# A change to a kernel

A Trainium2 kernel in raw Bass. Each change is traced through the code before it is run; then its result is given, and at the end why.

## The inputs

From the reference program:

~~~python
kernel_name = 'mk_gnn_ffn_d1_gnn_r8_ab3d14'
~~~

The reference program's inputs, by name, type and shape:

~~~text
x: float32 [12500, 256]
src: int32 [212500]
dst: int32 [212500]
L0_gnn_W: float32 [256, 256]
L0_gnn_att_src: float32 [4, 64]
L0_gnn_att_dst: float32 [4, 64]
L0_gnn_bias: float32 [256]
L0_gnn_ln_gamma: float32 [256]
L0_gnn_ln_beta: float32 [256]
L0_ffn_Wr: float32 [256, 8]
L0_ffn_br: float32 [8]
L0_ffn_W1: float32 [8, 256, 512]
L0_ffn_b1: float32 [8, 512]
L0_ffn_W2: float32 [8, 512, 256]
L0_ffn_b2: float32 [8, 256]
L0_ffn_gamma: float32 [256]
L0_ffn_beta: float32 [256]
~~~

## The kernel

This version passes the check below. Parts that the changes do not touch are left out, as marked.

~~~python
from contextlib import ExitStack
import math
import concourse.bass as bass
from concourse import mybir
F32 = mybir.dt.float32
BF16 = mybir.dt.bfloat16
I16 = mybir.dt.int16
I32 = mybir.dt.int32
U32 = mybir.dt.uint32
ALU = mybir.AluOpType
ACT = mybir.ActivationFunctionType
X = mybir.AxisListType.X
P = 128
TILES = 14
EARLY = 10
ACT_TILES = 4
# ... lines 17 to 24 left out
RING = 4
# ... lines 26 to 32 left out
GROUP = 512
# ... lines 34 to 43 left out
class At:
    def __init__(self, k, mul, off):
        self.k, self.mul, self.off = k, mul, off
    def number(self, lead=0):
        return self.k * self.mul + (self.off + lead)
    def slot(self, lead=0, ring=None):
        return (self.off + lead) % (ring or self.mul)
    def landed(self, dmas, lead=0, ring=None):
        ring = ring or self.mul
        return self.k * (16 * dmas * (self.mul // ring)) + 16 * dmas * ((self.off + lead) // ring + 1)
class Ticks:
    def __init__(self, sem, names, back):
        self.sem, self.names, self.back, self.at = sem, names.split(), back, 0
# ... lines 57 to 61 left out
    def value(self, name, at, lead=0):
        n = len(self.names)
        return at.k * (n * at.mul) + ((at.off + lead + self.back) * n + self.names.index(name) + 1)
    def wait(self, eng, name, at, lead=0):
        eng.wait_ge(self.sem, self.value(name, at, lead))
# ... lines 67 to 74 left out
        self.at = self.names.index(ahead[0]) if ahead else 0
# ... lines 76 to 82 left out
        self.at = n if then else 0
def build(nc, x, src_t, dst, W, att_src, att_dst, g_bias, g_gamma, g_beta, Wr, br, W1, b1, W2, b2,
          f_gamma, f_beta, out, N, E):
    D = x.shape[1]
    H, C = att_src.shape
    NE, _, F = W1.shape
    KD, KF = D // P, F // P
    chunks, STEPS, BLOCKS, GROUPS = sizes(N, E)
# ... lines 91 to 93 left out
    TW = AD + H
# ... lines 95 to 104 left out
    QB = GROUP // P
# ... lines 106 to 114 left out
    with ExitStack() as ctx:
        def sb(name, shape, dt=F32):
            return ctx.enter_context(nc.sbuf_tensor(name, shape, dt))
        def sem(name):
            return ctx.enter_context(nc.semaphore(name))
        bank = [ctx.enter_context(nc.psum_tensor(f"bank{i}", [P, 512], F32)) for i in range(8)]
# ... lines 121 to 129 left out
        ones = sb("ones", [P, P])
# ... lines 131 to 209 left out
        wr_sb = sb("wr_sb", [P, KD, NE])
        rt = sb("rt", [1, 16, NE])
        top_i = sb("top_i", [1, NE], U32)
        top_ii = sb("top_ii", [1, NE], I32)
        wtop = sb("wtop", [P, 2])
        b1_sb = sb("b1_sb", [P, 2, KF])
        b2_sb = sb("b2_sb", [P, 2, D])
        b2_w = sb("b2_w", [P, D])
        fst = sb("fst", [P, QB, 6])
        fmv = sb("fmv", [P, QB, 2])
        ft = sb("ft", [P, QB])
        fv = sb("fv", [P, QB])
        fh = sb("fh", [P, QB])
        fq = sb("fq", [P, QB])
        flat_msg = msg[:, :, :, :].rearrange("p a t c -> p (a t c)")
        flat_rows = rows[:, :, :, :].rearrange("p a t c -> p (a t c)")
        flat_oh = oh[:, :, :, :].rearrange("p a t n -> p (a t n)")
        def part(flat, at, *shape):
            names = "abcd"[:len(shape)]
            assert at + math.prod(shape) <= flat.shape[1]
            return flat[:, at:at + math.prod(shape)].rearrange(
                f"p ({' '.join(names)}) -> p {' '.join(names)}", **dict(zip(names, shape)))
        n_in, n_row, n_xT = PAIR_RING * 2 * D, PAIR_RING * 2 * TW, 4 * KD * P
        x_in = part(flat_msg, 0, PAIR_RING, 2, D)
        row_out = part(flat_msg, n_in, PAIR_RING, 2, TW)
        xT = part(flat_msg, n_in + n_row, 2, 2, KD, P)
        w_att = part(flat_msg, n_in + n_row + n_xT, KD, 2, D)
        hT = part(flat_msg, 0, 2 * KF, GROUP)
        fxn = part(flat_msg, 2 * TILES * HC1 - 3 * QB * D, 3, QB, D)
        assert 2 * TILES * HC1 - 3 * QB * D >= max(TILES * HC1, 2 * KF * GROUP)
        slot_size, n_w = TILES * TW, 2 * KD * F
        EP = chunks * TILES
        wide = flat_rows[:, 0:EP].bitcast(I32)
        x_idx = flat_oh[:, 0:chunks * TILES].bitcast(I32)
        assert 2 * EP <= GATHERS * TW
        x_parts = [slice(i, min(i + X_BATCH, chunks)) for i in range(0, chunks, X_BATCH)]
        x_ring = X_SLOT * (RING - 1) // X_BATCH
        slot_parts = X_SLOT // X_BATCH
# ... lines 248 to 262 stand in the diff
        s_x = [sem(f"s_x{i}") for i in range(PAIR_RING)]
        s_tab = [sem(f"s_tab{i}") for i in range(PAIR_RING)]
        s_pad = sem("s_pad")
        s_sched = sem("s_sched")
        s_wide = sem("s_wide")
        s_narrow = sem("s_narrow")
# ... lines 269 to 272 left out
        s_win = [sem(f"s_win{i}") for i in range(RING)]
        s_xidx = sem("s_xidx")
        s_xrow = [sem(f"s_xrow{i}") for i in range(x_ring)]
        s_xsrc = [sem(f"s_xsrc{i}") for i in range(x_ring)]
        s_xrest = sem("s_xrest")
        s_xe = [sem(f"s_xe{i}") for i in range(2)]
# ... lines 279 to 285 stand in the diff
        s_stored = sem("s_stored")
        s_const = sem("s_const")
        s_pool = sem("s_pool")
        s_setup = sem("s_setup")
        s_once = sem("s_once")
        s_exp = sem("s_exp")
# ... lines 292 to 294 left out
        s_sp_held = sem("s_sp_held")
# ... lines 296 to 299 left out
        MSGS = [f"msg{i}" for i in range((TILES - ACT_TILES) // 2)]
        dve2 = Ticks(sem("dve2"), """
# ... lines 302 to 306 left out
        act2 = Ticks(sem("act2"), """oh_b* we we_act carry msgs0 ln2 y2 asrc^ msgs rexp acc carried nT oh* xrow xT wself selfm ln1 y1 xln xrstd""", 6)
        pe2 = Ticks(sem("pe2"), "nodemax* agg lT^ nT xrow xT lastT^ turned^ expand* carry half", 6)
        fin = At(0, 1, 0)
# ... lines 310 to 312 left out
        HID = [f"h{i}" for i in range(2 * KF)]
        def each(name, n=4):
            return " ".join(f"{name}_{i}" for i in range(n))
# ... lines 316 to 323 left out
        psX = [bank[i][:, :].rearrange("p (b k n) -> p b k n", b=2, k=KD) for i in (0, 1)]
        psH = [bank[i][:, 0:D + 2 * H] for i in (2, 3, 6, 7)]
        psW = bank[4][:, 0:D + 2 * H]
        psS = bank[5]
        psT, psR, psM = bank[0][0:SR, 0:P], bank[0][:, P:P + SR], bank[0][:, P + SR:P + 4 * SR]
        psO = [bank[i][:, :].bitcast(BF16)[:, 0:TILES // 2 * P] for i in (1, 2)]
        psE = bank[3][:, 0:3 * 2 * H * TILES]
        psA = bank[4][:, 0:HC1]
        psC = bank[5][0:1, 0:AW]
        psXT = [bank[5][:, 320:320 + P], bank[6][:, 328:328 + P]]
        psXR = bank[6][:, 64:64 + D + H]
        psV = bank[6][:, 0:TILES * H].rearrange("p (t h) -> p t h", h=H)
        psN = bank[7][:, 0:KD * (P + 1)].rearrange("p (k n) -> p k n", k=KD)
        psU = [bank[i][:, :] for i in range(PF)]
        psAl, psGa = [u[:, 0:HG] for u in psU], [u[:, HG:] for u in psU]
        psBe = [bank[i][:, :].rearrange("p (m n) -> p m n", m=2) for i in (4, 5)]
        psY = [bank[i][:, :].rearrange("p (q d) -> p q d", d=D) for i in (6, 7)]
        N_ATT = 3
        N_WX = N_ATT + 1
        N_LOWS = N_WX + 10
        N_DIAG = N_LOWS + 1 + 2 * 9 + 4
# ... lines 345 to 354 stand in the diff
        block = ctx.enter_context(nc.Block())
        def row(v):
            return v.rearrange("(a d) -> a d", a=1)
        def head_cols(ap):
            return ap.rearrange("p (h c) -> p h c", h=H)
        def over(ap, n):
            return ap.unsqueeze(len(ap.shape)).to_broadcast([*ap.shape, n])
        def hold(eng, counted, at=None):
            if at is None or not isinstance(at.k, int):
                eng.sem_inc(counted, 1)
        def four(k, step):
            for j in range(RING):
                step(At(k, RING, j + 1), -2, 5)
        def far_rounds(eng, total, step, long=False, left=0):
            end = left * RING + 3
            with eng.If(total > SURE * RING + 3):
                with eng.Fori(SURE - left, (STEPS - 3) // RING - left, WALK) as far:
                    with eng.If(far * RING + end < total):
                        with nc.Fori(far, far + WALK, engines=[eng.engine], hint_back_edge=long) as k:
# ... lines 374 to 376 left out
        def walk(eng, total, step, long=False, **final):
            early = eng.value_load(tot_i[0:1, 1:2], min_val=(SURE - 1) * RING + 3, max_val=STEPS - RING)
            for j in range(-4, 1):
                step(At(0, RING, j), -j, 5)
            for n in range(1, (SURE - 1) * RING + 1):
                step(At(0, RING, n), -2, 5)
            far_rounds(eng, total, step, long, left=1)
            for j in range(RING):
                step(At(early // RING, RING, j + 1), -2, 5, **(final if j == RING - 1 else {}))
        def among(lo, hi):
            return [lo <= lag <= hi for lag in (-2, -1, 0, 1, 2, 3, 4, 5)]
        def behind(total):
            return [At(total // RING, RING, j) for j in (1, 2, 3)]
        def each_pair(begin, end):
            return [At(p // PAIR_RING, PAIR_RING, p % PAIR_RING) for p in range(begin, end)]
        def pair_ahead(c):
            return (c - X_AHEAD) * PAIRS // chunks
        def stage(c):
            c = (c + x_turn * X_BATCH) % (x_ring * X_BATCH)
            return (c // X_SLOT + 1) * slot_size + c % X_SLOT * D
        def parts_of(slot):
            return [len(x_parts) - x_ring + (slot - 1) * slot_parts + j for j in range(slot_parts)]
        def x_rows_out(part):
            return (x_src.rearrange("(q i) d -> q (i d)", i=chunks)[:, part.start * D:part.stop * D],
                    flat_rows[:, bass.ds(stage(part.start), (part.stop - part.start) * D)])
# ... lines 402 to 411 left out
        def steps_to_run(eng):
            eng.wait_ge(s_setup, N_SETUP)
            return eng.value_load(tot_i[0:1, 0:1], min_val=SURE * RING + 3, max_val=STEPS)
        @block.sync
        def _(sp):
            sp.dma_start(wx[:, :, 0:D], W.rearrange("(k p) n -> p k n", p=P)).then_inc(s_w, 16)
            def load_pair(at, lead):
                sp.dma_start(x_in[:, at.slot(lead), :, :],
                             x[bass.ds(at.number(lead) * PAIR, PAIR), :].rearrange("(p b) d -> p b d", b=2))\
                  .then_inc(s_x[at.slot(lead)], 16)
            for b in range(3):
                load_pair(At(0, PAIR_RING, 0), b)
            sp.wait_ge(s_setup, 1)
# ... lines 425 to 427 left out
            for i, v in enumerate((g_bias, g_gamma, g_beta)):
                sp.dma_start(g_aff[:, i, :], row(v).to_broadcast([P, D])).then_inc(s_aff, 16)
            sp.dma_start(wr_sb[:, :, :], Wr.rearrange("(k p) e -> p k e", p=P)).then_inc(s_fwr, 16)
            sp.dma_start(rt[:, 0, :], row(br)).then_inc(s_fwr, 16)
            def store_pair(at, lead):
                p1_act.wait(sp, "lg1", at, lead)
                hold(sp, s_sp_held, at)
                sp.dma_start(table[bass.ds(at.number(lead) * PAIR, PAIR), :].rearrange("(p b) c -> p b c", b=2),
                             row_out[:, at.slot(lead), :, :]).then_inc(s_tab[at.slot(lead)], 16)
            def store_x(i):
                landed = sum(p.stop - p.start for p in x_parts[i % x_ring:i + 1:x_ring])
                sp.wait_ge(s_xrow[i % x_ring], 16 * landed)
                hold(sp, s_sp_held)
                sp.dma_start(*x_rows_out(x_parts[i])).then_inc(s_xsrc[i % x_ring], 16)
            def pair(at, more, stores=True):
                if more:
                    p1_pe.wait(sp, "T*", at, -2)
                    hold(sp, s_sp_held, at)
                    p1_dve.wait(sp, "stats*", at, -2)
                    hold(sp, s_sp_held, at)
# ... lines 448 to 464 left out
            def load_edges(at):
                slot = at.slot(1)
                c = entry(1, at, 5, chunks - 1)
                sp.dma_start(idx[slot][:, :], src_t[bass.ds(c * P, P), :]).then_inc(s_idx[slot], 16)
            def load_dst(slot, c):
                sp.dma_start(dst_s[:, slot, :], dst16.rearrange("(t o e) -> t o e", o=1, e=P)
                             [bass.ds(c * TILES, TILES), :, :].to_broadcast([TILES, R5, P])).then_inc(s_dst[slot], 16)
                sp.dma_start(dst_b[:, slot, :], dst16.rearrange("(a e) -> a e", e=CHUNK)
                             [bass.ds(c, 1), :].to_broadcast([P, CHUNK])).then_inc(s_dst[slot], 16)
            def load_window(at, lead):
                slot = at.slot(lead)
                w = entry(0, at, lead, N)
                sp.dma_start(tab_w[:, slot, :], table[bass.ds(w, P), :]).then_inc(s_win[slot], 16)
                sp.dma_start(x_w[:, slot, :], x[bass.ds(w, P), :]).then_inc(s_win[slot], 16)
            def store_xn(at, slot):
                w = entry(0, at, 0, N)
                sp.dma_start(xn_rows[bass.ds(w, P), :], xn[:, slot, :]).then_inc(s_xn, 16)
                sp.dma_start(xn_cols[:, :, bass.ds(w, P)].rearrange("k p n -> p k n"), xn_t[:, slot, :, :])\
                  .then_inc(s_xn, 16)
            def load_x(slot, c):
                sp.dma_start(xe[:, slot, :], x_src[bass.ds(c * P, P), :]).then_inc(s_xe[slot], 16)
            def step(at, lo, hi):
                before, prev, own, ahead, far, to_row, to_turn, to_load = among(lo, hi)
                if to_load:
                    dve2.wait(sp, "xstat", at, -1)
                    hold(sp, s_sp_held, at)
                    pe2.wait(sp, "xT", at, -1)
                    hold(sp, s_sp_held, at)
                    load_x(at.slot(5, 2), entry(1, at, 5, chunks - 1))
                if ahead:
                    sp.wait_ge(s_rows[at.slot(1)], rows_landed(at, 1))
                    hold(sp, s_sp_held, at)
                    load_edges(at)
                if far:
                    dve2.wait(sp, "ohT^", at)
                    hold(sp, s_sp_held, at)
                    load_dst(at.slot(0, 2), entry(1, at, 4, chunks - 1))
                if prev:
                    sp.wait_ge(s_mid, at.k * (16 * RING) + 16 * (at.off + 1))
                    hold(sp, s_sp_held, at)
                if prev:
                    dve2.wait(sp, "xmid", at)
                    hold(sp, s_sp_held, at)
                    w = entry(0, at, -1, N)
                    sp.dma_start(x_mid[bass.ds(w, P), :], x_o[:, at.slot(-1, 2), 0:D]).then_inc(s_mid, 16)
                    if ahead:
                        load_window(at, 3)
                if before:
                    sp.wait_ge(s_xn, at.k * (32 * RING) + 32 * (at.off + 1))
                    hold(sp, s_sp_held, at)
                    dve2.wait(sp, "xn", at)
                    hold(sp, s_sp_held, at)
                    act2.wait(sp, "nT", at)
                    hold(sp, s_sp_held, at)
                    store_xn(At(at.k, at.mul, at.off - 2), at.slot(0, 2))
# ... lines 520 to 527 left out
            hold(sp, s_sp_held)
# ... lines 529 to 531 left out
            for j in range(RING):
                pairs(IDX_AT[j], IDX_AT[j + 1])
                c = sp.value_load(step_tab[0:1, 1, TAB_LEAD + j:TAB_LEAD + j + 1], min_val=0, max_val=chunks - 1)
                sp.dma_start(idx[j][:, :], src_t[bass.ds(c * P, P), :]).then_inc(s_idx[j], 16)
# ... lines 536 to 539 left out
            for i, p in enumerate(x_parts):
# ... lines 541 to 543 left out
            hold(sp, s_sp_held)
            for j in range(2):
                load_dst(j, sp.value_load(step_tab[0:1, 1, TAB_LEAD + j:TAB_LEAD + j + 1], min_val=0, max_val=chunks - 1))
            x_left(sp, range(len(x_parts) - x_ring, len(x_parts)))
            load_x(0, sp.value_load(step_tab[0:1, 1, TAB_LEAD:TAB_LEAD + 1], min_val=0, max_val=chunks - 1))
# ... lines 549 to 551 left out
            def loop_step(at, lo, hi):
                step(at, lo, hi)
                if lo >= 1:
                    load_window(At(0, RING, 0), RING - lo)
                if lo == 1:
                    for i, v in enumerate((f_gamma, f_beta)):
# ... lines 558 to 561 left out
                    for r, n in col_pads:
                        sp.dma_start(xn_cols[:, :, r:r + n].rearrange("k p n -> p k n"),
                                     zeros[:, 0:n].unsqueeze(1).to_broadcast([P, KD, n])).then_inc(s_pad, 16)
                if lo == 0:
                    sp.wait_ge(s_pad, 16 * (2 * len(pads) + len(col_pads)))
                    hold(sp, s_sp_held, at)
            walk(sp, total, loop_step)
            ahead_of_last, last, over_last = behind(total)
            step(ahead_of_last, -2, 0)
            def load_rows(at, lead, to, rows_of):
                sp.dma_start(to[:, at.slot(lead), :, :],
                             rows_of[bass.ds(at.number(lead) * GROUP, GROUP), :].rearrange("(q p) d -> p q d", p=P))\
                  .then_inc(s_fx[at.slot(lead)], 16)
            def load_cols(at, lead):
                sp.dma_start(fxT[:, at.slot(lead), :, :],
                             xn_cols[:, :, bass.ds(at.number(lead) * GROUP, GROUP)].rearrange("k p n -> p k n"))\
# ... lines 578 to 580 left out
                load_rows(at, lead, fxn, xn_rows)
                load_rows(at, lead, fx, x_mid)
            dve2.wait(sp, MSGS[-1], last, -2)
            hold(sp, s_sp_held)
            act2.wait(sp, "msgs", last, -2)
            hold(sp, s_sp_held)
# ... lines 587 to 592 stand in the diff
                load_cols(At(0, 3, 0), g)
                load_rows(At(0, 3, 0), g, fxn, xn_rows)
            step(over_last, -2, -1)
            fin_act.wait(sp, "nT", fin)
            hold(sp, s_sp_held)
            sp.wait_ge(s_xn, (total + 2) * 32)
            hold(sp, s_sp_held)
            store_xn(last, 0)
            for slot in range(RING):
                for sem_, n in ((s_idx, (total + (RING - 1 + RING - 1 - slot)) // RING * 16),
                                (s_win, (total + (1 + RING - 1 - slot)) // RING * 32)):
                    sp.wait_ge(sem_[slot], n)
                    hold(sp, s_sp_held)
            for slot in range(2):
                sp.wait_ge(s_dst[slot], (total + (1 + 2 - slot)) // 2 * 32)
                hold(sp, s_sp_held)
                sp.wait_ge(s_xe[slot], (total + (RING - slot)) // 2 * 16)
                hold(sp, s_sp_held)
# ... lines 611 to 620 stand in the diff
                sp.dma_start(w2_sb[:, i, :, :],
                             W2[bass.ds(e, 1), :, :].rearrange("o (k p) f -> p (o k) f", p=P)).then_inc(s_fw2, 16)
                sp.dma_start(b2_sb[:, i, :], b2[bass.ds(e, 1), :].to_broadcast([P, D])).then_inc(s_fw2, 16)
            sp.wait_ge(s_mid, (total + 2) * 16)
            hold(sp, s_sp_held)
            sp.wait_ge(s_xn, (total + 3) * 32)
            hold(sp, s_sp_held)
            sp3.credit(sp)
            with sp.Fori(0, (GROUPS - 1) // 6) as k:
                for j in range(6):
                    at3, at2 = At(k * 2, 3, j), At(k * 3, 2, j)
                    dve3.wait(sp, "out", at2, -1)
                    hold(sp, s_sp_held)
                    load_group(at3, 2)
                    dve3.wait(sp, "out", at2)
                    hold(sp, s_sp_held)
                    sp.dma_start(out[bass.ds(at2.number() * GROUP, GROUP), :].rearrange("(q p) d -> p q d", p=P),
                                 fo[:, at2.slot(), :, :]).then_inc(s_stored, 16)
                    sp.wait_ge(s_stored, at2.k * 32 + 16 * (j + 1))
                    hold(sp, s_sp_held)
                    sp3.skip(sp, ["stored"], at2)
            last = At(0, 2, GROUPS - 1)
            dve3.wait(sp, "out", last)
            hold(sp, s_sp_held)
            tail = [(r, min(P, N - r)) for r in range((GROUPS - 1) * GROUP, N, P)]
            for q, (r, n) in enumerate(tail):
                sp.dma_start(out[r:r + n, :], fo[0:n, last.slot(), q, :]).then_inc(s_stored, 16)
            sp.wait_ge(s_stored, 16 * (GROUPS - 1 + len(tail)))
            for j in range(3):
                sp.wait_ge(s_fx[j], 48 * len([g for g in range(GROUPS + 1) if g % 3 == j]))
        @block.gpsimd
        def _(pool):
            pool.iota(iota_col[:, :], [[0, 1]], base=0, channel_multiplier=1,
                      allow_small_or_imprecise_dtypes=True).then_inc(s_const, 1)
            pool.memset(ones[:, :], 1.0).then_inc(s_const, 1)
# ... lines 656 to 662 left out
            def gather_x(c):
# ... lines 664 to 669 left out
                pool.indirect_dma_start(flat_rows[:, bass.ds(stage(c), D)], None, x,
                                        bass.IndirectOffsetOnAxis(ap=x_idx[:, c * TILES + GATHERS:(c + 1) * TILES], axis=0),
# ... lines 672 to 682 left out
            def gather(at, lo, hi, repeated=False, cell=0, tiles=GATHERS):
# ... lines 684 to 691 left out
                if not first_row:
                    act2.wait(pool, "msgs", at, -3)
                    hold(pool, s_granted, at)
                    dve2.wait(pool, MSGS[-1], at, -3)
# ... lines 696 to 703 left out
                for t in range(GATHERS):
# ... lines 705 to 709 left out
                    if t < tiles:
                        n = LAST_ROWS if tiles < GATHERS and t == tiles - 1 else P
                        pool.indirect_dma_start(rows[0:n, slot, t, :], None, table,
                                                bass.IndirectOffsetOnAxis(ap=idx[slot][0:n, t:t + 1], axis=0),
                                                bounds_check=None, oob_is_err=False).then_inc(s_rows[slot], 16)
            for n in range(-4, SURE * RING + 1):
                gather(At(0, RING, n), -n if n < 1 else -2, 5)
# ... lines 717 to 720 left out
            pool.wait_ge(s_once, 4)
            for g in range(GROUPS - 1):
                at, at3 = At(0, 2, g), At(0, 3, g)
                b11, b21 = [fxT[:, at3.slot(), k, 0:HG] for k in range(KD)]
                b12, b22 = [fxT[:, at3.slot(), k, HG:] for k in range(KD)]
                pool.wait_ge(s_fx[at3.slot()], at3.landed(3))
# ... lines 727 to 734 left out
        def _(pe):
# ... lines 736 to 750 left out
            pe.wait_ge(s_setup, N_ATT)
            for k in range(KD):
                mm = pe.matmul(psW[:, D:], ones[:, :], wx[:, k, D:], start=(k == 0), stop=(k == KD - 1))
            mm.then_inc(s_once, 1)
            pe.wait_ge(s_setup, N_WX)
# ... lines 756 to 771 left out
            pe.wait_ge(s_setup, N_LOWS)
            pe.matmul(psS[:, 0:256], ones[0:1, :], lows[0:1, 1, :], start=True, stop=True)
            pe.matmul(psS[:, 256:512], ones[0:1, :], lows[0:1, 2, :], start=True, stop=True).then_inc(s_once, 1)
            pairs(SCHED_AT[0], SCHED_AT[1])
            pe.wait_ge(s_setup, N_DIAG)
# ... lines 777 to 780 left out
            mm.then_inc(s_once, 1)
# ... lines 782 to 789 left out
            def step(at, lo, hi, late=True, before_carry=0):
                s, q = at.slot(0, 2), at.slot(-1, 2)
                before, prev, own, ahead, far, to_row, to_turn, to_load = among(lo, hi)
                def sums(tiles, of, lead):
                    for t in tiles:
                        if t == TILES - ACT_TILES:
                            act2.wait(pe, "msgs0", at, lead)
                        elif t == TILES - ACT_TILES // 2:
                            act2.wait(pe, "msgs", at, lead)
                        elif t % 2 == 0 and t // 2 < len(MSGS):
                            dve2.wait(pe, MSGS[t // 2], at, lead)
                        mm = pe.matmul(psA, oh[:, of, t, :], msg[:, of, t, :], start=(t == 0), stop=(t == TILES - 1))
                    return mm
                if ahead:
                    dve2.wait(pe, "LAST_LO*", at)
# ... lines 805 to 824 left out
                if before:
                    dve2.wait(pe, "xn", at)
                    dve2.wait(pe, "zsum", at, -1)
# ... lines 828 to 833 left out
                if to_row:
                    dve2.wait(pe, MSGS[-1], at)
# ... lines 836 to 841 left out
                if to_turn:
                    pe.wait_ge(s_xe[at.slot(4, 2)], at.landed(1, 4, 2))
                    dve2.wait(pe, MSGS[-1], at)
# ... lines 845 to 851 left out
                if far:
                    dve2.wait(pe, "LASTMAX^", at)
                    pe2.mark("lastT^", pe.matmul(psR, lastmax[:, :], ident[0:SR, 0:SR], start=True, stop=True))
                    dve2.wait(pe, "ohT^", at)
# ... lines 856 to 862 left out
                if ahead:
                    dve2.wait(pe, "LO*", at)
# ... lines 865 to 873 left out
                if prev:
                    dve2.wait(pe, "merged3", at)
# ... lines 876 to 880 left out
                if own:
                    act2.wait(pe, "acc", at)
                    pe2.mark("half", sums(range(before_carry, EARLY), s, 0))
                else:
                    pe2.skip(pe, ["half"], at)
            walk(pe, total, step)
            ahead_of_last, last, over_last = behind(total)
            step(ahead_of_last, -2, 1)
# ... lines 889 to 895 stand in the diff
                    return w1_sb[:, e, k, (2 * h + i) * P:(2 * h + i + 1) * P]
                def combo(c, m):
                    e, h = divmod(m, KF // 2)
# ... lines 899 to 905 stand in the diff
                    if m % 2:
                        pe3.mark(f"P2_{m // 2}", mm)
                pool3.wait(pe, "T4", at)
                pe.wait_ge(s_setup, N_COMBOS)
                for m in range(PF):
                    act3.wait(pe, f"p1_{m}", at)
                    pe3.mark(f"P5_{m}", pe.matmul(psGa[m], combo(0, m), fx_c[:, 0, :], start=False, stop=True,
                                                  skip_group_check=True))
                for m in range(PF):
                    act3.wait(pe, f"p5_{m}", at)
                    pe3.mark(f"P6_{m}", pe.matmul(psAl[m], combo(1, m), fx_c[:, 1, :], start=False, stop=True,
                                                  skip_group_check=True))
                for m in range(PF):
                    act3.wait(pe, f"u2_{m}", at)
                    pe3.mark(f"P7_{m}", pe.matmul(psAl[m], combo(2, m), fx_c[:, 2, :], start=False, stop=True,
                                                  skip_group_check=True))
                for m in range(PF):
                    dve4.wait(pe, f"c22_{m}", at)
                    pe3.mark(f"P4_{m}", pe.matmul(psAl[m], block_of(1, 1, m), fx_c[:, 3, :], start=False, stop=True,
                                                  skip_group_check=True))
                for m in range(PF):
# ... lines 927 to 932 stand in the diff
                    for f in range(2 * KF):
                        e, fk = divmod(f, KF)
                        if q == QB // 2 and f % 2 == 0:
                            act3.wait(pe, f"c12_{f // 2}", at)
                        mm = pe.matmul(psY[q // 2][:, q % 2, :], hT[:, f, q * P:(q + 1) * P], w2_sb[:, e, fk, :],
                                       start=(f == 0), stop=(f == 2 * KF - 1))
                pe3.mark("out", mm)
            def last_group(at, at3):
                n = QL * P
                pe.wait_ge(s_fx[at3.slot()], at3.landed(3))
                for f in range(2 * KF):
                    e, fk = divmod(f, KF)
# ... lines 945 to 947 left out
                    for k in range(KD):
                        mm = pe.matmul(psU[f % len(psU)][:, 0:n], w1_sb[:, e, k, fk * P:(fk + 1) * P],
                                       fxT[:, at3.slot(), k, 0:n], start=(k == 0), stop=(k == KD - 1))
                    fin_pe3.mark(HID[f], mm)
                dve3.wait(pe, "res", at, -1)
                for q in range(QL):
                    for f in range(2 * KF):
                        e, fk = divmod(f, KF)
                        if q == 0:
                            fin_act3.wait(pe, HID[f], fin)
                        mm = pe.matmul(psY[q // 2][:, q % 2, :], hT[:, f, q * P:(q + 1) * P], w2_sb[:, e, fk, :],
                                       start=(f == 0), stop=(f == 2 * KF - 1))
                fin_pe3.mark("out", mm)
            fin_dve.wait(pe, "xn", fin)
            dve2.wait(pe, "zsum", over_last)
            for k in range(KD):
                mm = pe.matmul(psN[:, k, :], xn[:, 0, k * P:(k + 1) * P], turn_by[:, 2, :], start=True, stop=True)
            mm.then_inc(s_once, 1)
            pe.wait_ge(s_setup, N_MEAN)
            pe.wait_ge(s_fwr, 64)
# ... lines 968 to 977 stand in the diff
        @block.scalar
        def _(act):
            x_lists = src_t[0:chunks * P, :].rearrange("(q i) t -> q (i t)", i=chunks)
            act.dma_start(x_idx[:, 0:X_FIRST * TILES], x_lists[:, 0:X_FIRST * TILES]).then_inc(s_xidx, 16)
            for i, v in enumerate((att_src, att_dst)):
# ... lines 983 to 1010 left out
            pair_rstd(At(0, PAIR_RING, 0), 0)
# ... lines 1012 to 1017 left out
            def step(at, lo, hi, late=True, missing=0):
                s, q = at.slot(0, 2), at.slot(-1, 2)
                before, prev, own, ahead, far, to_row, to_turn, to_load = among(lo, hi)
                def copy_one_hots(to):
                    half = TILES // 2
                    for i in range(2):
                        ins = act.activation(to[:, i * half:(i + 1) * half, :],
# ... lines 1025 to 1040 left out
                if own:
                    dve2.wait(act, "DMIN", at)
# ... lines 1043 to 1056 left out
                if before:
                    dve2.wait(act, "mv_m", at)
# ... lines 1059 to 1075 left out
                if prev:
                    dve2.wait(act, "r_d", at)
                    act2.mark("rexp", act.activation(r_f[:, :], r_d[:, :], ACT.Exp))
                    pe2.wait(act, "agg", at)
                    dve2.wait(act, "biased3", at, -1)
# ... lines 1081 to 1116 left out
                if own:
                    dve2.wait(act, "self_d", at)
# ... lines 1119 to 1127 left out
                if prev:
                    dve2.wait(act, "mv", at)
# ... lines 1130 to 1134 left out
                if to_turn:
                    dve2.wait(act, "xvar", at)
# ... lines 1137 to 1142 left out
            ahead_of_last, last, over_last = behind(total)
# ... lines 1144 to 1150 left out
            act.wait_ge(s_setup, N_MEAN)
# ... lines 1152 to 1154 left out
            for n in N_EXP:
                act.wait_ge(s_setup, n)
                act.activation(rt[:, 13, :], rt[:, 14, :], ACT.Exp).then_inc(s_exp, 1)
            act3.credit(act)
            def group(at):
                def bias(i, m):
                    e, h = divmod(m, KF // 2)
                    return b1_sb[:, e, 2 * h + i:2 * h + i + 1]
                for m in range(PF):
                    pe3.wait(act, f"P1_{m}", at)
                    act3.mark(f"p1_{m}", act.activation(hT[:, 2 * m, 0:HG], psAl[m], ACT.Copy))
                for m in range(PF):
                    pe3.wait(act, f"P5_{m}", at)
                    act3.mark(f"p5_{m}", act.activation(hT[:, 2 * m + 1, HG:], psGa[m], ACT.Copy))
                for m in range(PF):
                    pe3.wait(act, f"P6_{m}", at)
                    act3.mark(f"u2_{m}", act.activation(hT[:, 2 * m, HG:], psAl[m], ACT.Copy))
                for m in range(PF):
                    if m % 2 == 0:
                        dve4.wait(act, f"c11_{m // 2}", at)
                    act3.mark(f"c11_{m}", act.activation(hT[:, 2 * m, 0:HG], hT[:, 2 * m, 0:HG], ACT.Gelu, bias=bias(0, m)))
                for m in range(PF):
                    pe3.wait(act, f"P4_{m}", at)
                    act3.mark(f"c21_{m}", act.activation(hT[:, 2 * m + 1, 0:HG], psAl[m], ACT.Gelu, bias=bias(1, m)))
                for m in range(PF):
                    dve4.wait(act, f"c22_{m}", at)
                    act3.mark(f"c22_{m}", act.activation(hT[:, 2 * m + 1, HG:], hT[:, 2 * m + 1, HG:], ACT.Gelu, bias=bias(1, m)))
                for m in range(PF):
                    dve4.wait(act, f"c12_{m}", at)
                    act3.mark(f"c12_{m}", act.activation(hT[:, 2 * m, HG:], hT[:, 2 * m, HG:], ACT.Gelu, bias=bias(0, m)))
# ... lines 1185 to 1196 left out
        def _(dve):
            done = [0]
            def link(ins):
                done[0] += 1
                ins.then_inc(s_setup, 1)
                dve.wait_ge(s_setup, done[0])
# ... lines 1203 to 1238 left out
            dve.wait_ge(s_once, 1)
# ... lines 1240 to 1266 left out
            dve.wait_ge(s_once, 2)
# ... lines 1268 to 1300 left out
            dve.wait_ge(s_once, 3)
# ... lines 1302 to 1313 left out
            def step(at, lo, hi):
# ... lines 1315 to 1322 left out
                def done(name):
                    if name not in left_out:
                        dve2.wait(dve, name, at)
# ... lines 1326 to 1362 left out
                pr, part = psR.rearrange("p (t r) -> p t r", r=R5), [last_p[:, :, i, :] for i in range(3)]
# ... lines 1364 to 1382 left out
                mark(own, "D", lambda: dve.tensor_tensor(le[:, :, :], ze[:, :, :], edge_v[:, :, H:], ALU.subtract))
# ... lines 1384 to 1530 left out
            ahead_of_last, last, over_last = behind(total)
# ... lines 1532 to 1560 left out
            def halves(at):
# ... lines 1562 to 1566 left out
                for m in range(PF):
                    pe3.wait(dve, f"P7_{m}", at)
                    dve4.mark(f"c22_{m}", dve.tensor_tensor(hT[:, 2 * m + 1, HG:], psAl[m], hT[:, 2 * m + 1, HG:], ALU.add))
                for m in range(PF):
                    pe3.wait(dve, f"P3_{m}", at)
                    dve4.mark(f"c12_{m}", dve.tensor_tensor(hT[:, 2 * m, HG:], psGa[m], hT[:, 2 * m, HG:], ALU.add))
            def summed(at, at3, n_q, out):
                y = fo[:, at.slot(), 0:n_q, :]
                out()
                sp3.wait(dve, "stored", at, -2)
                for i in range(0, n_q, 2):
                    n = min(2, n_q - i)
                    ins = dve.tensor_tensor(y[:, i:i + n, :], psY[i // 2][:, 0:n, :], fxn[:, at3.slot(), i:i + n, :], ALU.add)
                dve3.mark("res", ins)
            def finished(at, at3, n_q):
                y = fo[:, at.slot(), 0:n_q, :]
# ... lines 1583 to 1585 left out
                dve3.mark("b2", dve.tensor_tensor(y, y, b2_w[:, :].unsqueeze(1).to_broadcast([P, n_q, D]), ALU.add))
# ... lines 1587 to 1589 left out
                for q in range(n_q):
                    ins = dve.scalar_tensor_tensor(out=y[:, q, :], in0=y[:, q, :], scalar=fmv[:, q, 0:1],
                                                   in1=f_aff[:, 0, :], op0=ALU.subtract, op1=ALU.mult)
# ... lines 1593 to 1599 left out
                dve3.mark("out", dve.tensor_tensor(y, y, fx[:, at3.slot(), 0:n_q, :], ALU.add))
# ... lines 1601 to 1603 left out
            dve2.wait(dve, "xmid", over_last)
# ... lines 1605 to 1611 left out
            fin_dve.mark("xn", dve.tensor_scalar(xn[:, 0, :], x_o[:, 0, 0:D], x_o[:, 0, D:D + 1], ln2[:, 3:4],
                                                 ALU.subtract, ALU.mult))
            dve.wait_ge(s_once, 4)
            link(dve.tensor_tensor(zcol[:, :], zcol[:, :], psN[:, :, P], ALU.add))
            assert done[0] == N_MEAN
            dve.wait_ge(s_once, 5)
            link(dve.scalar_tensor_tensor(out=rt[:, 1, :], in0=bank[4][0:1, 0:NE], scalar=1.0 / N, in1=rt[:, 0, :],
                                          op0=ALU.mult, op1=ALU.add))
            exps = [0]
            def softmax(src, to):
                link(dve.tensor_reduce(rt[:, 15, 0:1], rt[:, src, :], X, ALU.max))
                link(dve.tensor_scalar(rt[:, 14, :], rt[:, src, :], rt[:, 15, 0:1], None, ALU.subtract))
                assert done[0] == N_EXP[exps[0]]
                exps[0] += 1
                dve.wait_ge(s_exp, exps[0])
                link(dve.tensor_reduce(rt[:, 15, 1:2], rt[:, 13, :], X, ALU.add))
                link(dve.reciprocal(rt[:, 15, 2:3], rt[:, 15, 1:2]))
                link(dve.tensor_scalar(rt[:, to, :], rt[:, 13, :], rt[:, 15, 2:3], None, ALU.mult))
            softmax(1, 2)
            capacity = float(math.ceil(N * CAPACITY_FACTOR / NE))
            link(dve.tensor_scalar(rt[:, 3, :], rt[:, 2, :], float(N), 1e-30, ALU.mult, ALU.max))
            link(dve.reciprocal(rt[:, 4, :], rt[:, 3, :]))
            link(dve.tensor_scalar(rt[:, 5, :], rt[:, 4, :], capacity, 1.0, ALU.mult, ALU.min))
            link(dve.tensor_tensor(rt[:, 6, :], rt[:, 5, :], rt[:, 2, :], ALU.mult))
            link(dve.max(rt[:, 8, :], rt[:, 6, :]))
# ... lines 1637 to 1642 stand in the diff
            assert done[0] == N_EXP[exps[0]]
            dve.wait_ge(s_exp, exps[0] + 1)
            link(dve.tensor_reduce(rt[:, 15, 1:2], rt[:, 13, 0:2], X, ALU.add))
            link(dve.reciprocal(rt[:, 15, 2:3], rt[:, 15, 1:2]))
# ... lines 1647 to 1663 stand in the diff
                link(dve.tensor_scalar(flat, flat, wtop[:, i:i + 1], None, ALU.mult))
            link(dve.tensor_scalar(b2_w[:, :], b2_sb[:, 0, :], wtop[:, 0:1], None, ALU.mult))
            link(dve.scalar_tensor_tensor(out=b2_w[:, :], in0=b2_sb[:, 1, :], scalar=wtop[:, 1:2], in1=b2_w[:, :],
                                          op0=ALU.mult, op1=ALU.add))
            assert done[0] == N_EXPERT
            def groups(g, n_q=QB):
                return At(0, 2, g), At(0, 3, g), n_q
            for g in range(GROUPS - 1):
                at = At(0, 2, g)
# ... lines 1673 to 1677 left out
            whole, short = groups(GROUPS - 2), groups(GROUPS - 1, QL)
# ... lines 1679 to 1682 left out
def kernel(**inputs):
# ... lines 1684 to 1686 left out
    N, E = inputs["x"].shape[0], inputs["src"].shape[0]
    chunks, _, blocks, _ = sizes(N, E)
# ... lines 1689 to 1711 left out
~~~

## The check

Each version is built for the chip and then run in the instruction-level simulator with its race detector on. The run must end, and the outputs must be finite and agree with the reference within bounds. A version can fail by a data race, a semaphore race, a deadlock, NaN or inf, wrong values, a read of memory that it has not written, or a refusal by the build. The simulator fills memory that was never written with NaN and refuses most reads of bytes that still belong to an earlier tile. The race detector takes semaphore waits and drains, with what follows from them, as order. Queue order serves between TensorE's matmuls and transposes, except in the row-tile case below; on another engine it does not order a compute instruction's write after an earlier compute instruction's read, whatever the distance. It also counts as data races, when nothing orders them, two engines on one PSUM bank and 32-partition quadrant, reads included; two matmuls from different row tiles of one tiling mode into one bank and quadrant; and two Pool instructions in which different Q7 cores both read or both write the same 16 partitions, the cores being counted from each operand's start partition. A wait on an engine's compute instruction covers its earlier compute instructions. Most reads of SBUF or PSUM bytes last written under another tensor's name are refused, padding included.

## Change 1, to the kernel above

~~~diff
--- before.py
+++ after.py
@@ -248,15 +248,17 @@
         x_turn = -len(x_parts) % x_ring
         narrow = flat_rows[:, EP:2 * EP].bitcast(I16)[:, 0:EP]
         fx = part(flat_rows, 0, 3, QB, D)
-        w1_sb = part(flat_rows, slot_size, 2, KD, F)
-        w2_sb = part(flat_rows, slot_size + n_w, 2, KF, D)
-        fo = part(flat_rows, slot_size + 2 * n_w, 2, QB, D)
-        fxT = part(flat_rows, 3 * slot_size, 3, KD, GROUP)
+        n_all = NE * KD * F
+        w1_all = part(flat_rows, 3 * QB * D, NE, KD, F)
+        fxT = part(flat_rows, RING * slot_size - 3 * KD * GROUP, 3, KD, GROUP)
+        w1_sb = sb("w1_sb", [P, 2, KD, F])
+        w2_sb = sb("w2_sb", [P, 2, KF, D])
+        fo = sb("fo", [P, 2, QB, D])
         HG, PF = GROUP // 2, KF
         assert KD == 2 and KF % 2 == 0 and PF == 4
         w1_c = part(flat_oh, 0, 4, 2, KF // 2, P)
         fx_c = part(flat_oh, 4 * KF * P, 4, HG)
-        assert 3 * QB * D <= slot_size and slot_size + 2 * n_w + 2 * QB * D <= 3 * slot_size
+        assert 3 * QB * D + n_all <= RING * slot_size - 3 * KD * GROUP
         s_w = sem("s_w")
         s_att = sem("s_att")
         s_aff = sem("s_aff")
@@ -279,7 +281,7 @@
         s_mid = sem("s_mid")
         s_xn = sem("s_xn")
         s_fwr = sem("s_fwr")
-        s_fw1 = [[sem(f"s_fw1_{i}_{half}") for half in range(2)] for i in range(2)]
+        s_fw1 = sem("s_fw1")
         s_fb1 = sem("s_fb1")
         s_fw2 = sem("s_fw2")
         s_fx = [sem(f"s_fx{i}") for i in range(3)]
@@ -345,10 +347,11 @@
         N_SETUP = N_DIAG + 2
         N_MEAN = N_SETUP + 2 + 1
         N_PICKED = N_MEAN + 13
-        N_EXP = [N_MEAN + 3, N_PICKED + 2, N_PICKED + 7]
+        N_CHOSEN = [N_PICKED + 1, N_PICKED + 2]
+        N_COMBOS = N_PICKED + 6
+        N_EXP = [N_MEAN + 3, N_COMBOS + 2, N_COMBOS + 7]
         N_TOP = N_EXP[2] + 3
-        N_COMBOS = N_TOP + 5
-        N_EXPERT = N_COMBOS + 4
+        N_EXPERT = N_TOP + 5
         WTOP = 9
         pads = [(r, min(P, XO_ROWS - r)) for r in range(N, XO_ROWS, P)]
         col_pads = [(r, min(D, XO_ROWS - r)) for r in range(N, XO_ROWS, D)]
@@ -587,6 +590,12 @@
             for g in range(2):
                 load_rows(At(0, 3, 0), g, fx, x_mid)
             step(last, -2, 0)
+            dve2.wait(sp, MSGS[-1], last)
+            hold(sp, s_sp_held)
+            act2.wait(sp, "msgs", last)
+            hold(sp, s_sp_held)
+            sp.dma_start(w1_all.rearrange("p e k f -> p (e k) f"),
+                         W1.rearrange("e (k p) f -> p (e k) f", p=P)).then_inc(s_fw1, 16)
             pe2.wait(sp, "agg", last)
             hold(sp, s_sp_held)
             for g in range(2):
@@ -611,10 +620,6 @@
             sp.wait_ge(s_setup, N_PICKED)
             picked = [sp.value_load(top_ii[0:1, i:i + 1], min_val=0, max_val=NE - 1) for i in range(2)]
             for i, e in enumerate(picked):
-                for half in range(2):
-                    f = slice(half * F // 2, (half + 1) * F // 2)
-                    sp.dma_start(w1_sb[:, i, :, f], W1[bass.ds(e, 1), :, f].rearrange("o (k p) f -> p (o k) f", p=P))\
-                      .then_inc(s_fw1[i][half], 16)
                 sp.dma_start(b1_sb[:, i, :], b1[bass.ds(e, 1), :].rearrange("o (k p) -> p (o k)", p=P),
                              allow_slow_non_contiguous=True).then_inc(s_fb1, 16)
             for i, e in enumerate(picked):
@@ -889,7 +894,7 @@
             step(last, -2, 0, before_carry=EARLY // 2)
             step(over_last, -2, -1, late=LAST_LATE)
             pe3.credit(pe)
-            def group(at, at3):
+            def group(at, at3, between=None):
                 x0, x1 = [fxT[:, at3.slot(), k, 0:HG] for k in range(KD)], [fxT[:, at3.slot(), k, HG:] for k in range(KD)]
                 def block_of(i, k, m):
                     e, h = divmod(m, KF // 2)
@@ -899,7 +904,7 @@
                     return w1_c[:, c, e, h, :]
                 pe.wait_ge(s_fx[at3.slot()], at3.landed(3))
                 for m in range(PF):
-                    pe.wait_ge(s_fw1[m // 2][m % 2], 16)
+                    pe.wait_ge(s_setup, N_CHOSEN[m // (PF // 2)])
                     pe3.mark(f"P1_{m}", pe.matmul(psAl[m], block_of(0, 0, m), x0[0], start=True, stop=True))
                 for m in range(PF):
                     mm = pe.matmul(psBe[m // 2][:, m % 2, :], block_of(0, 1, m), x0[1], start=True, stop=True)
@@ -927,6 +932,8 @@
                     act3.wait(pe, f"c21_{m}", at)
                     pe3.mark(f"P3_{m}", pe.matmul(psGa[m], combo(3, m), x1[1], start=False, stop=True,
                                                   skip_group_check=True))
+                if between:
+                    between()
                 dve3.wait(pe, "res", at, -1)
                 pe.wait_ge(s_setup, N_EXPERT)
                 for q in range(QB):
@@ -968,10 +975,12 @@
             for k in range(KD):
                 mm = pe.matmul(bank[4][0:1, 0:NE], zcol[:, k:k + 1], wr_sb[:, k, :], start=(k == 0), stop=(k == KD - 1))
             mm.then_inc(s_once, 1)
-            pe.wait_ge(s_setup, N_TOP)
-            pe.matmul(bank[5][:, 0:2], ones[0:1, :], rt[0:1, WTOP, 0:2], start=True, stop=True).then_inc(s_once, 1)
-            pe.wait_ge(s_setup, N_TOP + 1)
-            with pe.Fori(0, (GROUPS - 1) // 6) as k:
+            def weights_out():
+                pe.wait_ge(s_setup, N_TOP)
+                pe.matmul(psY[1][:, 0, 0:2], ones[0:1, :], rt[0:1, WTOP, 0:2], start=True, stop=True).then_inc(s_once, 1)
+            for j in range(6):
+                group(At(0, 2, j), At(0, 3, j), weights_out if j == 0 else None)
+            with pe.Fori(1, (GROUPS - 1) // 6) as k:
                 for j in range(6):
                     group(At(k * 3, 2, j), At(k * 2, 3, j))
             last_group(At(0, 2, GROUPS - 1), At(0, 3, GROUPS - 1))
@@ -1637,6 +1646,18 @@
             link(dve.max_index(top_i[:, :], rt[:, 8, :], rt[:, 6, :]))
             link(dve.tensor_copy(top_ii[:, :], top_i[:, :]))
             assert done[0] == N_PICKED
+            picked = [dve.value_load(top_ii[0:1, i:i + 1], min_val=0, max_val=NE - 1) for i in range(2)]
+            dve.wait_ge(s_fw1, 16)
+            for i, e in enumerate(picked):
+                link(dve.tensor_copy(w1_sb[:, i, :, :].unsqueeze(1), w1_all[:, bass.ds(e, 1), :, :]))
+                assert done[0] == N_CHOSEN[i]
+            a11, a12, a21, a22 = [w1_sb[:, :, k, :].rearrange("p e (h i f) -> p e h i f", i=2, f=P)[:, :, :, i, :]
+                                  for i in range(2) for k in range(KD)]
+            link(dve.tensor_tensor(w1_c[:, 0, :, :, :], a21, a22, ALU.add))
+            link(dve.tensor_tensor(w1_c[:, 1, :, :, :], w1_c[:, 0, :, :, :], a11, ALU.subtract))
+            link(dve.tensor_tensor(w1_c[:, 2, :, :, :], a11, a21, ALU.subtract))
+            link(dve.tensor_tensor(w1_c[:, 3, :, :, :], a12, w1_c[:, 1, :, :, :], ALU.subtract))
+            assert done[0] == N_COMBOS
             softmax(6, 7)
             link(dve.max(rt[:, 8, :], rt[:, 7, :]))
             link(dve.tensor_scalar(rt[:, 14, :], rt[:, 8, :], rt[:, 8, 0:1], None, ALU.subtract))
@@ -1647,17 +1668,7 @@
             link(dve.tensor_scalar(rt[:, WTOP, 0:2], rt[:, 13, 0:2], rt[:, 15, 2:3], None, ALU.mult))
             assert done[0] == N_TOP
             dve.wait_ge(s_once, 6)
-            link(dve.tensor_copy(wtop[:, :], bank[5][:, 0:2]))
-            for e in range(2):
-                for half in range(2):
-                    dve.wait_ge(s_fw1[e][half], 16)
-            a11, a12, a21, a22 = [w1_sb[:, :, k, :].rearrange("p e (h i f) -> p e h i f", i=2, f=P)[:, :, :, i, :]
-                                  for i in range(2) for k in range(KD)]
-            link(dve.tensor_tensor(w1_c[:, 0, :, :, :], a21, a22, ALU.add))
-            link(dve.tensor_tensor(w1_c[:, 1, :, :, :], w1_c[:, 0, :, :, :], a11, ALU.subtract))
-            link(dve.tensor_tensor(w1_c[:, 2, :, :, :], a11, a21, ALU.subtract))
-            link(dve.tensor_tensor(w1_c[:, 3, :, :, :], a12, w1_c[:, 1, :, :, :], ALU.subtract))
-            assert done[0] == N_COMBOS
+            link(dve.tensor_copy(wtop[:, :], psY[1][:, 0, 0:2]))
             dve.wait_ge(s_fw2, 64)
             for i in range(2):
                 flat = w2_sb[:, i, :, :].rearrange("p k d -> p (k d)")
~~~

### Trace

1. The diff, hunk by hunk:
 - Layout: `w1_all` is new in `flat_rows`, `fxT` moves to the tail of `flat_rows`, and `w1_sb`, `w2_sb`, `fo` become tensors of their own.
 - Semaphores: four `s_fw1[i][half]` become one `s_fw1`.
 - Counts: `N_CHOSEN` is new; `N_COMBOS`, `N_EXP`, `N_EXPERT` are renumbered.
 - SP tail: two more waits and one DMA of all of `W1`; the per-expert `W1` loads go.
 - PE `group`: a `between` argument, a P1 wait on `N_CHOSEN`, a call to `between` after the P3 loop.
 - PE top: `weights_out` writes `psY[1]` (bank 7) instead of bank 5, the `N_TOP + 1` wait goes, six groups are unrolled, and `Fori` starts at 1.
 - DVE: two register-indexed copies and the four combos move ahead of the second softmax; `wtop` is read from `psY[1]`.

2. Layout. `KD == 2` and `PF == 4` give D = 256, F = 512; `QB = GROUP // P` gives QB = 4. `fx` takes elements 0 to 3071 of `flat_rows`. `w1_all` takes 3072 to 3072 + NE*1024. `fxT` takes the last 3*2*512 = 3072. The assert `3 * QB * D + n_all <= RING * slot_size - 3 * KD * GROUP` keeps them apart. The old assert gave 2*slot_size >= 4096 + 2048, so slot_size >= 3072 and `fxT` still lies inside ring slot 3. The three new tensors cost 8192 bytes per partition each, 24 KiB in all. The other allocations are partly left out, so the total cannot be formed.

3. Does the `W1` load overwrite live rows? `last` has offset 2, so ring slot 2; `last - 1` is in slot 1 and `last - 3` in slot 3. The load follows `dve2.wait(sp, MSGS[-1], last)` and `act2.wait(sp, "msgs", last)`. Those are the same two message reads that Pool waits for, at -3, before refilling a slot. The Pool tail is left out, but a gather for item `at + 1` follows messages of `at - 3`, and `step(over_last, -2, -1)` has no `own`. Nothing printed reads slots 1 to 3 after these waits.

4. Can those SP waits stall? They need item `last` to be processed. Its window was loaded by `load_window(at, 3)` in the loop, and `step(last, -2, 0)` comes just before, so its stores have been issued. No printed producer of these messages needs a later SP action. The new wait closes on the printed lines.

5. The DMA's shapes: `W1.rearrange("e (k p) f -> p (e k) f")` has an e step of KD*P*F, which is KD times the k step, so (e k) merges. It gives 16 to `s_fw1`, and DVE waits for 16. The Trainium skill's DMA page says that the full 16 means that all data landed.

6. DVE counts. From `N_PICKED`: two copies give +2, equal to `N_CHOSEN[1]`; four combos give +6, equal to `N_COMBOS`. `softmax(6, 7)` reaches its Exp after two links, `N_COMBOS + 2`. Three more links, `max` and the subtract give `N_COMBOS + 7`. The reduce, reciprocal and scale give `N_TOP`. Then `wtop`, two `flat` scalings and two `b2_w` links make `N_TOP + 5`, equal to `N_EXPERT`. All asserts hold.

7. The new DVE copies: `link` waits for `top_ii` before `value_load`, e lies in 0 to NE - 1, and `bass.ds(e, 1)` is within `w1_all`. Both sides are [P, 1, KD, F] in SBUF. `w1_sb` is written here before its first reads by the combos and by P1. `w1_c` overlays `flat_oh`, whose one-hots PE read before the matmul behind `s_once` 5, which DVE has already awaited.

8. Bank 7 for `weights_out`: `psN` used it, and DVE read it before `N_MEAN`, which PE awaited. The y matmuls into `psY` wait for `N_EXPERT`, which follows the `wtop` read. The bank sharing closes on that wait.

9. When does `weights_out` run? In group 0 PE issues in order: P1, the `psBe` matmuls (P2), P5, P6, P7, P4, P3, then `between()`. The P4 loop begins with `dve4.wait(pe, f"c22_{m}", at)`, and P3 with `act3.wait(pe, f"c21_{m}", at)`, where `c21_m` itself waits for `P4_m`. So the sixth `s_once` increment sits behind `c22_0` to `c22_3` of group 0.

10. Who marks `c22`? Only `halves`: `dve4.mark(f"c22_{m}", ...)`, after `pe3.wait(dve, f"P7_{m}", at)`. Does DVE reach `halves` for group 0 before it waits for `s_once` 6? DVE's order after `N_TOP` is `dve.wait_ge(s_once, 6)`, the `wtop` copy, `dve.wait_ge(s_fw2, 64)`, the `w2_sb` scalings, `b2_w`, `assert done[0] == N_EXPERT`, then `for g in range(GROUPS - 1)`. Everything from `N_PICKED` to that assert is printed, and it has no call of `halves`.

11. Could `halves` of group 0 stand earlier, in a left-out DVE line? It needs P7, hence P1, and PE holds `P1_0` at `pe.wait_ge(s_setup, N_CHOSEN[0])`, which DVE itself raises only after `N_PICKED`. A call earlier in DVE's stream would block as well. So the call can only follow `s_once` 6.

12. Could another increment supply the sixth `s_once`? The printed ones on PE are the attention product, the `lows` broadcast, the diagonal, `psN`, the router product, and `weights_out`; DVE waits for 1 to 5 at the matching places. Pool only waits on `s_once` 4. A sixth from elsewhere would have made the original wait meaningless, so `weights_out` is the one that counts.

13. Could the `c22` wait be met beforehand? `value` at At(0, 2, 0) with lead 0 asks for this group's tick; `credit` can only stand in for ticks before it. So PE stops at `P4_0` waiting for DVE, and DVE stops at `s_once` 6 waiting for PE. Previously `weights_out` was issued before any group, so this cycle did not exist.

14. Remaining places: `Fori(1, ...)` after six unrolled groups keeps group numbers continuous, with `At(k*3, 2, j)` at k = 1 starting at 6. ACT's P5, P6 and c11 steps need only earlier work. SP reaches its `w2_sb` load after `N_PICKED`, outside the cycle.

15. Weighing: overlays, counts and banks close, and SBUF space cannot be summed. The PE/DVE cycle is certain on every schedule: DVE needs `s_once` 6, PE gives it after P3, P3 is behind P4, and P4 needs `c22`, which DVE issues after `s_once` 6. The forecast is a hang in group 0, before any output is stored.

Verdict before the run: it deadlocks (chance of passing: 3 in 100).

### Result

The version deadlocked.

~~~text
DeadlockException: Deadlock detected!
simulate(): machine quiescent with 47 timeline(s) still parked — deadlock:
  core 0 I-16354: parked on SemWait { wait: SyncWait { sync_type: semaphore, id: 188, ant_name: Some("pe3"), wait_mode: sem_ge_imm, wait_value: Some(76), wait_reg: None }, receive_overhead_ns: 35 }
  core 0 I-29346: parked on SemWait { wait: SyncWait { sync_type: semaphore, id: 189, ant_name: Some("dve4"), wait_mode: sem_ge_imm, wait_value: Some(23), wait_reg: None }, receive_overhead_ns: 29 }
[cut]
~~~

## Trying a fix

Steps 9, 10 and 13 found this. The `dve4` wait for 23 fits PE at group 0's `c22_0`; the `pe3` wait for 76 is likely Pool, held on `P4_3`. The message is cut. Calling `between()` before P4 keeps the weights inside group 0.

~~~diff
--- before.py
+++ after.py
@@ -925,4 +925,6 @@
                     pe3.mark(f"P7_{m}", pe.matmul(psAl[m], combo(2, m), fx_c[:, 2, :], start=False, stop=True,
                                                   skip_group_check=True))
+                if between:
+                    between()
                 for m in range(PF):
                     dve4.wait(pe, f"c22_{m}", at)
@@ -933,6 +935,4 @@
                     pe3.mark(f"P3_{m}", pe.matmul(psGa[m], combo(3, m), x1[1], start=False, stop=True,
                                                   skip_group_check=True))
-                if between:
-                    between()
                 dve3.wait(pe, "res", at, -1)
                 pe.wait_ge(s_setup, N_EXPERT)
~~~

Up to P7, PE needs the chosen weights, the combos, Pool's sums and ACT's copies, none of which needs `s_once` 6. PE then supplies it, so DVE can raise `N_EXPERT` and reach `c22`. Bank 7 is still free until `N_EXPERT`, and no count changes. The risk is a race that the hang hid, in the moved `flat_rows` overlays or in left-out waits; the failing run already showed that the build accepts the space. Chance of passing: 84 in 100.

The patched version passed the check.

The pass confirms that the hang is gone and shows no second fault; a chip was not used. The patch cures the fault and adds no order beyond need: group 0's P4 must follow the `wtop` copy anyway, since DVE reaches `c22` after it. No part of the change is given up. The readings of 23 and 76 rest on left-out `Ticks` names and starts, and that of 76 also on Pool's left-out tail.

## Why change 1 failed

The deciding rule is this: each engine runs its stream in order, and a semaphore wait holds everything behind it. A producer may therefore not stand behind a wait that can be met only after its own consumer has received its result.

In the kernel before the change the same `c22` waits were harmless, because the weights matmul preceded every group.

A chip would hang too (not run): the Trainium skill's hang guide lists unsatisfiable semaphore waits as a cause.

The trace in hindsight. The forecast before the run was right, by the right cause. Steps 9 and 10 decided it.

Step 14 is false in "ACT's P5, P6 and c11 steps need only earlier work": c11 begins with `dve4.wait(act, f"c11_{m // 2}", at)`, a DVE tick, and no `dve4` mark is printed between `N_PICKED` and `assert done[0] == N_EXPERT`. ACT is therefore likely held by the same cycle at c11.

Step 13 on `credit` rested on left-out lines of `Ticks`; the hang bears it out. Step 3 leaned on the left-out Pool tail, and step 4 on the printed lines alone. The patched version keeps that layout and those waits, so its pass settles them in the simulator, and the unsummed SBUF space too.

To carry over. When an instruction is moved later in its engine's stream, list every wait that now precedes it there, and check that none needs, directly or through other engines, an instruction that the consumer of its result issues after waiting for it.
